# A change to a kernel

A Trainium2 kernel in raw Bass. Each change is traced through the code before it is run; then its result is given, and at the end why.

## The inputs

From the reference program:

~~~python
kernel_name = 'mk_vit_tower_d2_tok_img256_r4_b7e58d'
~~~

The reference program's inputs, by name, type and shape:

~~~text
x: float32 [8, 3, 128, 128]
L0_tok_Wp: float32 [768, 64]
L0_tok_bp: float32 [64]
L0_tok_W1: float32 [2, 64]
L0_tok_b1: float32 [64]
L0_tok_W2: float32 [64, 64]
L0_tok_b2: float32 [64]
L0_attn_gamma: float32 [64]
L0_attn_beta: float32 [64]
L0_attn_Wq: float32 [64, 256]
L0_attn_Wk: float32 [64, 256]
L0_attn_Wv: float32 [64, 256]
L0_attn_Wg: float32 [64, 256]
L0_attn_bg: float32 [256]
L0_attn_Wo: float32 [256, 64]
L0_attn_bo: float32 [64]
L0_ffn_Wr: float32 [64, 64]
L0_ffn_br: float32 [64]
L0_ffn_W1: float32 [64, 64, 128]
L0_ffn_b1: float32 [64, 128]
L0_ffn_W2: float32 [64, 128, 64]
L0_ffn_b2: float32 [64, 64]
L1_attn_W1: float32 [64, 64]
L1_attn_W2: float32 [64, 64]
L1_attn_bias: float32 [64]
L1_attn_memory_weights: float32 [41, 64]
L1_ffn_route_id: int32 [64]
L1_ffn_Wi: float32 [128, 64]
L1_ffn_bi: float32 [128]
L1_ffn_Wr: float32 [2, 16, 128, 128]
L1_ffn_br: float32 [2, 16, 128]
L1_ffn_Ws: float32 [2, 1, 128, 128]
L1_ffn_bs: float32 [2, 1, 128]
L1_ffn_Wo: float32 [64, 128]
L1_ffn_bo: float32 [64]
~~~

## The kernel

This version passes the check below.

~~~python
from contextlib import ExitStack
import concourse.bass as bass
from concourse import mybir
F32 = mybir.dt.float32
F32R = mybir.dt.float32r
BF16 = mybir.dt.bfloat16
I32 = mybir.dt.int32
U32 = mybir.dt.uint32
ALU = mybir.AluOpType
ACT = mybir.ActivationFunctionType
AX = mybir.AxisListType
P = 128
B, CH, IMG, PATCH = 8, 3, 128, 16
NP = IMG // PATCH
T = NP * NP
N = B * T
J = N // P
TJ = T // J
D = 64
HEADS, HC = 8, 32
E, HID = 64, 128
TAPS = 40
PAIRS = TAPS // 2 + 1
NL, NE = 2, 16
EPS = 1e-5
SCALE = 1.0 / (HC ** 0.5) / (T ** 0.5)
KP = CH * PATCH
POS = dict(grid=(3, N), pos_w1=(3, D))
EARLY = dict(ident=(P, P), fold=(P, D), pos_w2=(D + 2, D), gamma=(P, 1), beta=(P, 1),
             bg=(P, HEADS), expert_no=(P, E), off_head=(D, D), part_no=(P, 1), bo_row=(P, D))
LATE = dict(route=(P, T), wr=(D + 1, E), b1_t=(HID, E), b2e=(E, D), w2c=(P, D), mw_t=(P, PAIRS + 1), w1c=(D, D),
            bias_row=(P, D), wi_t=(D, HID), bi=(HID, 1), bs=(HID, NL), ws=(HID, NL * HID), br=(NE, NL * HID),
            wo2_t=(HID, D), bo2_row=(P, D))
KB = CH * PATCH * PATCH // P
PAIR_BANKS = (3, 5, 6, 4, 1, 7)
RING = len(PAIR_BANKS)
FFN_BANKS = (7, 0)
GATE_STEP = 2
TURN_STEP = 2
PEELED = 2
WARM = (0, 0, 0, 0, 0, 0, 0, 0, 0, 0, 0, 0, 0, 0, 0, 0, 0)
def build_tower(nc, I, out):
    with ExitStack() as ctx:
        def sb(name, shape, dt=F32):
            return ctx.enter_context(nc.sbuf_tensor(name, shape, dt))
        def sem(name):
            return ctx.enter_context(nc.semaphore(name))
        bank = [ctx.enter_context(nc.psum_tensor(f"bank{i}", [P, 512], F32)) for i in range(8)]
        gates_dram = nc.dram_tensor("gates_dram", (E, N), F32, kind="Internal")
        pos_table = sb("pos_table", [3, N + D])
        early = sb("early", [P, sum(c for _, c in EARLY.values())])
        late = sb("late", [P, sum(c for _, c in LATE.values())])
        def part(tile, table, name):
            at = 0
            for n, (rows, cols) in table.items():
                if n == name:
                    return tile[0:rows, at:at + cols]
                at += cols
        ident = part(early, EARLY, "ident")
        fold = part(early, EARLY, "fold")
        grid = part(pos_table, POS, "grid")
        pos_w1 = part(pos_table, POS, "pos_w1")
        pos_w2 = part(early, EARLY, "pos_w2")
        gamma = part(early, EARLY, "gamma")
        beta = part(early, EARLY, "beta")
        bg = part(early, EARLY, "bg")
        expert_no = part(early, EARLY, "expert_no")
        off_head = part(early, EARLY, "off_head")
        part_no = part(early, EARLY, "part_no")[0:NE]
        bo_row = part(early, EARLY, "bo_row")
        route = part(late, LATE, "route").bitcast(I32)
        wr = part(late, LATE, "wr")
        b1_t = part(late, LATE, "b1_t")
        b2e = part(late, LATE, "b2e")
        w2c = part(late, LATE, "w2c")
        mw_t = part(late, LATE, "mw_t")
        w1c = part(late, LATE, "w1c")
        bias_row = part(late, LATE, "bias_row")
        wi_t = part(late, LATE, "wi_t")
        bi = part(late, LATE, "bi")
        bs = part(late, LATE, "bs")
        ws = part(late, LATE, "ws")
        br = part(late, LATE, "br").rearrange("e (l o) -> e l o", l=NL)
        wo2_t = part(late, LATE, "wo2_t")
        bo2_row = part(late, LATE, "bo2_row")
        wide = sb("wide", [P, 8 * N])
        patches = wide[:, 0:KB * N].rearrange("p (k n) -> p k n", k=KB)
        wp = sb("wp", [P, KB, D])
        zeros = sb("zeros", [P, N], BF16)
        pos_hid = sb("pos_hid", [D + 2, N])
        room = sb("room", [P, 5 * TJ * D])
        emb_half = room[:, 9 * N:10 * N]
        h0b = sb("h0b", [P, J, D])
        h1 = sb("h1", [P, J, D])
        h2b = sb("h2b", [P, J, D])
        h3b = sb("h3b", [P, J, D])
        h4 = sb("h4", [P, J, D])
        stats = sb("stats", [P, J, 6])
        mean_var = sb("mean_var", [P, J, 2])
        std = sb("std", [P, J])
        rstd = sb("rstd", [P, J])
        eps = sb("eps", [P, 2])
        table_turn = sb("table_turn", [P, 2])
        centred = sb("centred", [P, J, D])
        xn = sb("xn", [P, J, D])
        mn_t = sb("mn_t", [P, 2, P])
        neg_bg = sb("neg_bg", [P, HEADS])
        w_qkvg = sb("w_qkvg", [P, 4, HEADS, D])
        q4 = room[:, 0 * N:2 * N].rearrange("p (l h b) -> p l h b", l=TJ, h=HEADS)
        k4 = room[:, 2 * N:4 * N].rearrange("p (l h b) -> p l h b", l=TJ, h=HEADS)
        v4 = room[:, 4 * N:6 * N].rearrange("p (l h b) -> p l h b", l=TJ, h=HEADS)
        gexp = sb("gexp", [P, HEADS, TJ, B])
        g4 = sb("g4", [P, HEADS, TJ, B])
        vt = room[0:D, 6 * N:10 * N].rearrange("p (l c) -> p l c", l=TJ)
        sm = sb("sm", [D, D])
        sm_max = sb("sm_max", [D, 1])
        sm_bias = sb("sm_bias", [D, 1])
        sm_exp = sb("sm_exp", [D, D])
        sm_sum = sb("sm_sum", [D, 1])
        sm_rec = sb("sm_rec", [D, 1])
        att = sb("att", [D, D])
        att_t = sb("att_t", [D, D])
        o4 = gexp
        wo_diag = sb("wo_diag", [P, HEADS, J * D])
        x2_one = sb("x2_one", [D + 1, N])
        x_ab = sb("x_ab", [P, 2, N], F32R)
        w1_raw = sb("w1_raw", [P, E // 2, HID])
        w1_hl = sb("w1_hl", [P, E, HID], F32R)
        w2e = sb("w2e", [HID, E, D])
        top8 = sb("top8", [P, J, 8])
        top_i = sb("top_i", [P, J, 8], U32)
        top_f = sb("top_f", [P, 2, J])
        gap = sb("gap", [P, J])
        gap_exp = sb("gap_exp", [P, J])
        gate_sum = sb("gate_sum", [P, J])
        gate = sb("gate", [P, 2, J])
        chosen = sb("chosen", [P, 2, J, E])
        comb = sb("comb", [P, J, E])
        gates_sb = room[:, 0:RING * N].rearrange("p (i n) -> p i n", i=RING)
        c_t = room[0:D, 9 * N:10 * N]
        hb = wide[:, 0:4 * N].rearrange("p (u n) -> p u n", u=4)
        prod = wide[:, 4 * N:6 * N].rearrange("p (i n) -> p i n", i=2)
        half = sb("half", [P, N])
        mw_rel = sb("mw_rel", [P, PAIRS])
        wc = sb("wc", [P, PAIRS, D])
        w_total = sb("w_total", [D, D])
        xp = sb("xp", [P, B + N])
        total = sb("total", [D, B])
        route_f = sb("route_f", [P, NP, B])
        route_x = sb("route_x", [P, N])
        mask_t = sb("mask_t", [NE, N])
        wr_t = w1_raw
        ws_t = sb("ws_t", [HID, NL, HID])
        x4_t = room[0:D, 8 * N:9 * N]
        hf = wide[:, 4 * N:7 * N].rearrange("p (l n) -> p l n", l=NL + 1)
        hm = wide[:, 0:4 * N].rearrange("p (u n) -> p u n", u=4)
        dma = {n: sem("dma_" + n) for n in ("pos", "early", "late", "wp", "qkvg", "wo", "w2e", "wr_t", "gates_out", "out")}
        dma_x = [sem(f"dma_x{k}") for k in range(KB // 2)]
        dma_gates = [sem(f"dma_gates{u}") for u in range(RING)]
        dma_w1 = [sem(f"dma_w1_{k}") for k in range(8)]
        zeroed = sem("zeroed")
        pool_step = sem("pool_step")
        dve_step = sem("dve_step")
        act_step = sem("act_step")
        pos_made = sem("pos_made")
        pos_relu = sem("pos_relu")
        emb_made = sem("emb_made")
        emb_kept = sem("emb_kept")
        tok_made = sem("tok_made")
        var_ready = sem("var_ready")
        std_ready = sem("std_ready")
        x_norm = sem("x_norm")
        x1_turned = sem("x1_turned")
        mn_a = sem("mn_a")
        mn_b = sem("mn_b")
        proj_made = sem("proj_made")
        proj_act = sem("proj_act")
        score_made = sem("score_made")
        vt_made = sem("vt_made")
        vt_act = sem("vt_act")
        vt_dve = sem("vt_dve")
        sm_bias_ready = sem("sm_bias_ready")
        sm_exp_ready = sem("sm_exp_ready")
        att_ready = sem("att_ready")
        att_turned = sem("att_turned")
        att_t_ready = sem("att_t_ready")
        o_made = sem("o_made")
        o_gated = sem("o_gated")
        h1_made = sem("h1_made")
        x2_turned = sem("x2_turned")
        x2_kept = sem("x2_kept")
        x_split = sem("x_split")
        x_high = sem("x_high")
        ws_kept = sem("ws_kept")
        logit_made = sem("logit_made")
        table_step = sem("table_step")
        gap_ready = sem("gap_ready")
        gap_exp_ready = sem("gap_exp_ready")
        comb_ready = sem("comb_ready")
        c_turned = sem("c_turned")
        c_kept = sem("c_kept")
        w1_split = sem("w1_split")
        h_made = sem("h_made")
        h_relu = sem("h_relu")
        out_made = sem("out_made")
        prod_ready = sem("prod_ready")
        acc_ready = sem("acc_ready")
        logits_read = sem("logits_read")
        t3_made = sem("t3_made")
        x3_turned = sem("x3_turned")
        xp_top = sem("xp_top")
        xp_low = sem("xp_low")
        total_ready = sem("total_ready")
        wc_ready = sem("wc_ready")
        conv_made = sem("conv_made")
        conv_kept = sem("conv_kept")
        t4_made = sem("t4_made")
        x4_turned = sem("x4_turned")
        x4_kept = sem("x4_kept")
        mask_ready = sem("mask_ready")
        ffn_made = sem("ffn_made")
        ffn_relu = sem("ffn_relu")
        hm_ready = sem("hm_ready")
        hm_used = sem("hm_used")
        t5_made = sem("t5_made")
        h4_ready = sem("h4_ready")
        h_kept = sem("h_kept")
        h1_kept = sem("h1_kept")
        block = ctx.enter_context(nc.Block())
        @block.sync
        def _(sp):
            sp.dma_start(wp[:, :, :], I["wp"]).then_inc(dma["wp"], 16)
            for k in range(KB // 2):
                sp.dma_start(patches[:, 2 * k:2 * k + 2, :], I["patches"][:, 2 * k:2 * k + 2, :]).then_inc(dma_x[k], 16)
            sp.dma_start(early[:, :], I["early"]).then_inc(dma["early"], 16)
            sp.dma_start(w_qkvg[:, :, :, :], I["qkvg"]).then_inc(dma["qkvg"], 16)
            def load_w1(k):
                if k >= 4:
                    sp.wait_ge(w1_split, k - 3)
                for r in range(2):
                    sp.dma_start(w1_raw[r * D:(r + 1) * D, (k % 4) * 8:(k % 4 + 1) * 8, :],
                                 I["w1"][:, 8 * k:8 * k + 8, :]).then_inc(dma_w1[k], 16)
            for k in range(4):
                load_w1(k)
            sp.dma_start(wo_diag[:, :, :], I["wo_diag"]).then_inc(dma["wo"], 16)
            sp.dma_start(late[:, :], I["late"]).then_inc(dma["late"], 16)
            sp.dma_start(w2e[:, :, :], I["w2e"]).then_inc(dma["w2e"], 16)
            for k in range(4, 8):
                load_w1(k)
            def spread(i, u, used):
                if used is not None:
                    sp.wait_ge(prod_ready, used)
                sp.dma_start(gates_sb[:, u, :], gates_dram.ap()[bass.ds(i * 2, 2), :].unsqueeze(1).to_broadcast([2, D, N])).then_inc(dma_gates[u], 16)
            sp.wait_ge(c_kept, 1)
            sp.dma_start(gates_dram.ap(), c_t[:, :]).then_inc(dma["gates_out"], 16)
            sp.wait_ge(dma["gates_out"], 16)
            for i in range(RING):
                spread(i, i, None)
            sp.wait_ge(w1_split, 8)
            sp.dma_start(wr_t[:, :, :], I["wr_t"]).then_inc(dma["wr_t"], 16)
            with sp.Fori(1, E // 2 // RING) as g:
                for u in range(RING):
                    spread(g * RING + u, u, g * RING + (u - RING + 1))
            for i in range(E // 2 // RING * RING, E // 2):
                spread(i, i % RING, i - RING + 1)
            sp.wait_ge(h4_ready, 1)
            sp.dma_start(out, h4[:, :, :]).then_inc(dma["out"], 16)
            sp.wait_ge(dma["out"], 16)
        @block.gpsimd
        def _(pool):
            steps = [0]
            def kept(ins):
                steps[0] += 1
                ins.then_inc(pool_step, 1)
                pool.wait_ge(pool_step, steps[0])
            filled = [0]
            def fill(tile, value):
                filled[0] += 1
                nc.gpsimd.memset(tile, value).then_inc(zeroed, 1)
                pool.wait_ge(zeroed, filled[0])
            fill(zeros[:, :], 0.0)
            fill(pos_hid[D:D + 2, :], 1.0)
            fill(eps[:, 0:1], EPS)
            fill(eps[:, 1:2], EPS * EPS)
            fill(x2_one[D:D + 1, :], 1.0)
            fill(xp[D:P, 0:B], 0.0)
            def split_w1(k):
                es = slice(k * E // 8, (k + 1) * E // 8)
                raw = slice((k % 4) * 8, (k % 4 + 1) * 8)
                pool.wait_ge(dma_w1[k], 32)
                kept(nc.gpsimd.tensor_scalar(w1_hl[:, es, :], w1_raw[:, raw, :], 1.0, 0.0, ALU.mult, ALU.add))
                nc.gpsimd.tensor_tensor(w1_hl[D:P, es, :], w1_raw[D:P, raw, :], w1_hl[D:P, es, :].bitcast(F32),
                                        ALU.subtract).then_inc(w1_split, 1)
                pool.wait_ge(w1_split, k + 1)
            pool.wait_ge(dma["late"], 16)
            kept(nc.gpsimd.tensor_tensor(mw_rel[:, :], mw_t[:, 0:PAIRS], mw_t[:, PAIRS:PAIRS + 1].to_broadcast([P, PAIRS]), ALU.subtract))
            kept(nc.gpsimd.tensor_tensor(wc[:, :, :], mw_rel[:, :].unsqueeze(2).to_broadcast([P, PAIRS, D]),
                                         w2c.unsqueeze(1).to_broadcast([P, PAIRS, D]), ALU.mult))
            kept(nc.gpsimd.tensor_copy(wc[0:D, 0, :], w1c))
            nc.gpsimd.tensor_tensor(w_total[:, :], mw_t[0:D, PAIRS:PAIRS + 1].to_broadcast([D, D]), w2c[0:D],
                                    ALU.mult).then_inc(wc_ready, 1)
            pool.wait_ge(wc_ready, 1)
            for k in range(8):
                split_w1(k)
        @block.scalar
        def _(act):
            A = nc.scalar.activation
            def root(n, scale, which):
                act.wait_ge(var_ready, J * (n + 1))
                A(std[:, :], mean_var[:, :, 1], ACT.Sqrt, bias=eps[:, which:which + 1], scale=scale).then_inc(std_ready, 1)
            def load_table(func, k):
                A(table_turn[:, k:k + 1], eps[:, 0:1], func).then_inc(table_step, 1)
            act.dma_start(pos_table[:, :], I["pos"]).then_inc(dma["pos"], 16)
            act.wait_ge(zeroed, 6)
            load_table(ACT.Sqrt, 0)
            act.wait_ge(pos_made, 1)
            A(pos_hid[0:D, :], bank[3][0:D, :], ACT.Relu).then_inc(pos_relu, 1)
            act.wait_ge(emb_made, 1)
            A(emb_half[:, :], bank[0][:, :], ACT.Copy).then_inc(emb_kept, 1)
            root(0, 1.0 + EPS, 1)
            load_table(ACT.Exp, 1)
            act.wait_ge(x1_turned, 1)
            A(mn_t[:, :, :].rearrange("p q n -> p (q n)"), bank[4][:, 0:2 * P], ACT.Identity, bias=beta, scale=gamma).then_inc(mn_a, 1)
            act.wait_ge(x_norm, 1)
            for h in range(HEADS):
                act.wait_ge(proj_made, 1 + h // 4)
                A(gexp[:, h, :, :].rearrange("p l b -> p (l b)"), bank[6 + h // 4][:, (h % 4) * P:(h % 4 + 1) * P], ACT.Exp,
                  bias=neg_bg[:, h:h + 1], scale=-1.0).then_inc(proj_act, 1)
            for m, dst in enumerate((q4, k4, v4)):
                for r in range(2):
                    act.wait_ge(proj_made, 3 + 2 * m + r)
                    A(dst[:, :, 4 * r:4 * r + 4, :].rearrange("p l h b -> p h l b"),
                      bank[2 * m + r][:, :].rearrange("p (h l b) -> p h l b", h=4, b=B), ACT.Copy).then_inc(proj_act, 1)
            act.wait_ge(sm_bias_ready, 1)
            A(sm_exp[:, :], sm[:, :], ACT.Exp, bias=sm_bias[:, 0:1], scale=SCALE, accum_out=sm_sum[:, 0:1]).then_inc(sm_exp_ready, 1)
            for k in (0, 2):
                act.wait_ge(vt_made, k + 1)
                A(vt[:, 4 * k:4 * k + 4, :].rearrange("p l c -> p (l c)"), bank[1 + k][0:D, :], ACT.Copy).then_inc(vt_act, 1)
            act.wait_ge(table_step, 1)
            load_table(ACT.Sqrt, 0)
            root(1, 1.0, 0)
            act.wait_ge(table_step, 2)
            load_table(ACT.Exp, 1)
            act.wait_ge(x_norm, 2)
            A(h1[:, :, :].rearrange("p j d -> p (j d)"), bank[3][:, 0:J * D], ACT.Copy).then_inc(h1_kept, 1)
            act.wait_ge(x2_turned, 1)
            A(x2_one[0:D, :], bank[4][0:D, :], ACT.Copy).then_inc(x2_kept, 1)
            A(x_ab[0:D, 0, :], bank[4][0:D, :], ACT.Copy).then_inc(x_high, 1)
            act.wait_ge(dma["late"], 16)
            def relu(e, u, pairs_out):
                act.wait_ge(h_made, e + 1)
                if pairs_out is not None:
                    act.wait_ge(out_made, pairs_out)
                A(hb[:, u, :], bank[(0, 2)[u % 2]][:, :], ACT.Relu, bias=b1_t[:, bass.ds(e, 1)]).then_inc(h_relu, 1)
            for e in range(4 * PEELED):
                if e == GATE_STEP:
                    act.wait_ge(gap_ready, 1)
                    A(gap_exp[:, :], gap[:, :], ACT.Exp).then_inc(gap_exp_ready, 1)
                if e == 2 * TURN_STEP + 1:
                    act.wait_ge(c_turned, 1)
                    A(c_t[:, :], bank[1][0:D, :], ACT.Copy).then_inc(c_kept, 1)
                relu(e, e % 4, e // 2 - 1 if e >= 4 else None)
            with act.Fori(PEELED, E // 4) as g:
                for u in range(4):
                    relu(g * 4 + u, u, g * 2 + (u // 2 - 1))
            act.wait_ge(table_step, 3)
            load_table(ACT.Sqrt, 0)
            root(2, 1.0, 0)
            act.wait_ge(x3_turned, 1)
            A(xp[0:D, 0:N], bank[1][0:D, :], ACT.Copy).then_inc(xp_top, 1)
            act.wait_ge(conv_made, 1)
            A(half[:, :], bank[2][:, :], ACT.Copy).then_inc(conv_kept, 1)
            root(3, 1.0, 0)
            act.wait_ge(x4_turned, 1)
            A(x4_t[:, :], bank[5][0:D, :], ACT.Copy).then_inc(x4_kept, 1)
            act.wait_ge(ffn_made, 1)
            A(hf[:, 0, :], bank[6][:, :], ACT.Relu, bias=bi[:, 0:1]).then_inc(ffn_relu, 1)
            for l in range(NL):
                act.wait_ge(hm_used, (l + 1) * NE)
                A(hf[:, l + 1, :], bank[FFN_BANKS[l]][:, :], ACT.Relu, bias=bs[:, l:l + 1]).then_inc(ffn_relu, 1)
        @block.vector
        def _(dve):
            V = nc.vector
            steps = [0]
            def count(ins):
                steps[0] += 1
                ins.then_inc(dve_step, 1)
            def settle():
                dve.wait_ge(dve_step, steps[0])
            def kept(ins):
                count(ins)
                settle()
            def res(b):
                return bank[b][:, 0:J * D].rearrange("p (j d) -> p j d", j=J)
            def keep(n, b, bias, dst):
                V.tensor_tensor(dst[:, :, :], res(b), bias.unsqueeze(1).to_broadcast([P, J, D]), ALU.add).then_inc(h_kept, 1)
            def layer_norm(n, src, dst):
                for j in range(J):
                    count(V.bn_stats(stats[:, j, :], src[:, j, :]))
                settle()
                for j in range(J):
                    V.bn_aggr(mean_var[:, j, :], stats[:, j, :]).then_inc(var_ready, 1)
                dve.wait_ge(var_ready, J * (n + 1))
                kept(V.tensor_tensor(centred[:, :, :], src, mean_var[:, :, 0:1].to_broadcast([P, J, D]), ALU.subtract))
                dve.wait_ge(std_ready, n + 1)
                kept(V.reciprocal(rstd[:, :], std[:, :]))
                V.tensor_tensor(dst, centred[:, :, :], rstd[:, :].unsqueeze(2).to_broadcast([P, J, D]), ALU.mult).then_inc(x_norm, 1)
            dve.wait_ge(dma["early"], 16)
            kept(V.tensor_scalar(neg_bg[:, :], bg, -1.0, None, ALU.mult))
            dve.wait_ge(tok_made, 1)
            layer_norm(0, res(2), xn[:, :, :])
            keep(0, 2, bo_row, h0b)
            dve.wait_ge(proj_act, HEADS)
            kept(V.tensor_scalar(gexp[:, :, :, :], gexp[:, :, :, :], 1.0, None, ALU.add))
            count(V.reciprocal(g4[:, :, :, :], gexp[:, :, :, :]))
            dve.wait_ge(score_made, 1)
            kept(V.tensor_tensor(sm[:, :], bank[0][0:D, 0:D], off_head, ALU.add))
            kept(V.tensor_reduce(sm_max[:, :], sm[:, :], AX.X, ALU.max))
            V.tensor_scalar(sm_bias[:, :], sm_max[:, :], -SCALE, None, ALU.mult).then_inc(sm_bias_ready, 1)
            dve.wait_ge(sm_exp_ready, 1)
            kept(V.reciprocal(sm_rec[:, :], sm_sum[:, :]))
            V.tensor_scalar(att[:, :], sm_exp[:, :], sm_rec[:, 0:1], None, ALU.mult).then_inc(att_ready, 1)
            for k in (1, 3):
                dve.wait_ge(vt_made, k + 1)
                V.tensor_copy(vt[:, 4 * k:4 * k + 4, :].rearrange("p l c -> p (l c)"), bank[1 + k][0:D, :]).then_inc(vt_dve, 1)
            dve.wait_ge(att_turned, 1)
            V.tensor_copy(att_t[:, :], bank[0][0:D, D:2 * D]).then_inc(att_t_ready, 1)
            for k in range(2):
                dve.wait_ge(o_made, k + 1)
                ls = slice(8 * k, 8 * k + 8)
                V.tensor_tensor(o4[:, :, ls, :], bank[(7, 1)[k]][:, :].rearrange("p (l h b) -> p h l b", h=HEADS, b=B),
                                g4[:, :, ls, :], ALU.mult).then_inc(o_gated, 1)
            dve.wait_ge(h1_made, 1)
            dve.wait_ge(x1_turned, 1)
            layer_norm(1, res(3), xn[:, :, :])
            dve.wait_ge(x2_turned, 1)
            kept(V.tensor_copy(x_ab[D:P, 1, :], bank[4][D:P, :]))
            V.tensor_tensor(x_ab[D:P, 0, :], bank[4][D:P, :], x_ab[D:P, 1, :].bitcast(F32), ALU.subtract).then_inc(x_split, 1)
            dve.wait_ge(x2_kept, 1)
            dve.wait_ge(x_high, 1)
            V.tensor_tensor(x_ab[0:D, 1, :], x2_one[0:D, :], x_ab[0:D, 0, :].bitcast(F32), ALU.subtract).then_inc(x_split, 1)
            dve.wait_ge(logit_made, 1)
            for j in range(J):
                count(V.max(top8[:, j, :], bank[7][:, j * E:(j + 1) * E]))
            settle()
            V.tensor_tensor(gap[:, :], top8[:, :, 1], top8[:, :, 0], ALU.subtract).then_inc(gap_ready, 1)
            for j in range(J):
                V.max_index(top_i[:, j, :], top8[:, j, :], bank[7][:, j * E:(j + 1) * E]).then_inc(logits_read, 1)
            dve.wait_ge(logits_read, J)
            kept(V.tensor_copy(top_f[:, :, :].rearrange("p k j -> p j k"), top_i[:, :, 0:2]))
            kept(V.tensor_tensor(chosen[:, :, :, :], top_f[:, :, :].unsqueeze(3).to_broadcast([P, 2, J, E]),
                                 expert_no.unsqueeze(1).unsqueeze(1).to_broadcast([P, 2, J, E]), ALU.is_equal))
            dve.wait_ge(gap_exp_ready, 1)
            kept(V.tensor_scalar(gate_sum[:, :], gap_exp[:, :], 1.0, None, ALU.add))
            kept(V.reciprocal(gate[:, 0, :], gate_sum[:, :]))
            kept(V.tensor_tensor(gate[:, 1, :], gate[:, 0, :], gap_exp[:, :], ALU.mult))
            kept(V.tensor_tensor(chosen[:, :, :, :], chosen[:, :, :, :], gate[:, :, :].unsqueeze(3).to_broadcast([P, 2, J, E]), ALU.mult))
            V.tensor_tensor(comb[:, :, :], chosen[:, 0, :, :], chosen[:, 1, :, :], ALU.add).then_inc(comb_ready, 1)
            def gated(i, u, times, k):
                dve.wait_ge(out_made, i + 1)
                dve.wait_ge(dma_gates[u], times * 16)
                V.tensor_tensor(prod[:, k, :], bank[PAIR_BANKS[u]][:, :], gates_sb[:, u, :], ALU.mult).then_inc(prod_ready, 1)
            def summed(i, k):
                dve.wait_ge(prod_ready, i + 1)
                dve.wait_ge(acc_ready, i)
                V.tensor_tensor(half[:, :], half[:, :], prod[:, k, :], ALU.add).then_inc(acc_ready, 1)
            gated(0, 0, 1, 0)
            dve.wait_ge(prod_ready, 1)
            V.tensor_copy(half[:, :], prod[:, 0, :]).then_inc(acc_ready, 1)
            for i in range(1, RING):
                gated(i, i, 1, i % 2)
                summed(i, i % 2)
            with dve.Fori(1, E // 2 // RING) as g:
                for u in range(RING):
                    gated(g * RING + u, u, g + 1, u % 2)
                    summed(g * RING + u, u % 2)
            for i in range(E // 2 // RING * RING, E // 2):
                gated(i, i % RING, i // RING + 1, i % 2)
                if i < E // 2 - 1:
                    summed(i, i % 2)
            dve.wait_ge(t3_made, 1)
            layer_norm(2, res(0), xn[:, :, :])
            keep(2, 0, bias_row, h2b)
            dve.wait_ge(x3_turned, 1)
            V.tensor_copy(xp[D:P, B:B + N], bank[1][D:P, :]).then_inc(xp_low, 1)
            dve.wait_ge(xp_top, 1)
            V.tensor_reduce(total[:, :], xp[0:D, 0:N].rearrange("p (t b) -> p b t", b=B), AX.X, ALU.add).then_inc(total_ready, 1)
            dve.wait_ge(dma["late"], 16)
            kept(V.tensor_copy(route_f[:, :, :], route.rearrange("p (b y) -> p y b", b=B)))
            kept(V.tensor_copy(route_x[:, :].rearrange("p (y x b) -> p y x b", y=NP, b=B),
                               route_f[:, :, :].unsqueeze(2).to_broadcast([P, NP, NP, B])))
            V.tensor_scalar(mask_t[:, :], route_x[0:NE, :], part_no, None, ALU.is_equal).then_inc(mask_ready, 1)
            V.tensor_tensor(ws_t[:, :, :], ws.rearrange("p (l o) -> p l o", l=NL), ident.unsqueeze(1).to_broadcast([P, NL, P]),
                            ALU.add).then_inc(ws_kept, 1)
            dve.wait_ge(t4_made, 1)
            layer_norm(3, res(3), xn[:, :, :])
            keep(3, 3, bo2_row, h3b)
            for l in range(NL):
                dve.wait_ge(ffn_relu, l + 1)
                for e in range(NE):
                    n = l * NE + e
                    if n >= 4:
                        dve.wait_ge(hm_used, n - 3)
                    V.scalar_tensor_tensor(hm[:, n % 4, :], route_x[:, :], float(e), hf[:, l, :], ALU.is_equal, ALU.mult).then_inc(hm_ready, 1)
            dve.wait_ge(t5_made, 1)
            V.tensor_copy(h4[:, :, :], res(1)).then_inc(h4_ready, 1)
        @block.tensor
        def _(pe):
            mm = nc.tensor.matmul
            def keep_warm(n, b=5):
                for _ in range(n):
                    mm(bank[b][:, :], zeros[:, 0:P], zeros[:, :], start=True, stop=True)
            def turn_twice(dst, made):
                for j in range(J):
                    for r in range(2):
                        last = mm(bank[dst][r * D:(r + 1) * D, j * P:(j + 1) * P], xn[:, j, :], ident, start=True, stop=True)
                last.then_inc(made, 1)
            pe.wait_ge(zeroed, 1)
            keep_warm(WARM[0])
            pe.wait_ge(dma["wp"], 16)
            for k in range(KB):
                if k == 2:
                    pe.wait_ge(dma["pos"], 16)
                    mm(bank[3][0:D, :], pos_w1, grid, start=True, stop=True).then_inc(pos_made, 1)
                if k % 2 == 0:
                    pe.wait_ge(dma_x[k // 2], 16)
                r = k % 2
                last = mm(bank[0][r * D:(r + 1) * D, :], wp[:, k, :], patches[:, k, :], start=(k < 2), stop=(k >= KB - 2))
            last.then_inc(emb_made, 1)
            pe.wait_ge(dma["early"], 16)
            pe.wait_ge(pos_relu, 1)
            pe.wait_ge(zeroed, 2)
            keep_warm(WARM[1])
            pe.wait_ge(emb_kept, 1)
            for j in range(J):
                dst = bank[2][:, j * D:(j + 1) * D]
                mm(dst, pos_hid[:, j * P:(j + 1) * P], pos_w2, start=True, stop=False)
                last = mm(dst, emb_half[:, j * P:(j + 1) * P], fold, start=False, stop=True)
            last.then_inc(tok_made, 1)
            keep_warm(WARM[2])
            pe.wait_ge(x_norm, 1)
            for q in range(2):
                last = nc.tensor.transpose(bank[4][:, q * P:(q + 1) * P], xn[:, 2 * q:2 * q + 2, :].rearrange("p r d -> p (r d)"), ident)
            last.then_inc(x1_turned, 1)
            keep_warm(WARM[3])
            pe.wait_ge(dma["qkvg"], 16)
            pe.wait_ge(mn_a, 1)
            for n, m in enumerate((3, 0, 1, 2)):
                if n == 2:
                    pe.wait_ge(h_kept, 1)
                for h in range(HEADS):
                    for q in range(2):
                        last = mm(bank[2 * m + h // 4][q * D:(q + 1) * D, (h % 4) * P:(h % 4 + 1) * P],
                                  w_qkvg[:, m, h, :], mn_t[:, q, :], start=True, stop=True)
                    if h % 4 == 3:
                        last.then_inc(proj_made, 1)
            pe.wait_ge(proj_act, HEADS + 4)
            for l in range(TJ):
                last = mm(bank[0][0:D, 0:D], q4[:, l, :, :].rearrange("p h b -> p (h b)"),
                          k4[:, l, :, :].rearrange("p h b -> p (h b)"), start=(l == 0), stop=(l == TJ - 1))
            last.then_inc(score_made, 1)
            pe.wait_ge(proj_act, HEADS + 6)
            for l in range(TJ):
                last = nc.tensor.transpose(bank[1 + l // 4][0:D, (l % 4) * P:(l % 4 + 1) * P],
                                           v4[:, l, :, :].rearrange("p h b -> p (h b)"), ident)
                if l % 4 == 3:
                    last.then_inc(vt_made, 1)
            keep_warm(WARM[4])
            pe.wait_ge(att_ready, 1)
            nc.tensor.transpose(bank[0][0:D, D:2 * D], att[:, :], ident[0:D, 0:D]).then_inc(att_turned, 1)
            keep_warm(WARM[5])
            pe.wait_ge(att_t_ready, 1)
            pe.wait_ge(vt_act, 2)
            pe.wait_ge(vt_dve, 2)
            for l in range(TJ):
                last = mm(bank[(7, 1)[l // 8]][:, (l % 8) * D:(l % 8 + 1) * D], vt[:, l, :], att_t[:, :], start=True, stop=True)
                if l % 8 == 7:
                    last.then_inc(o_made, 1)
            def open_with(dst, kept_h):
                mm(bank[dst][:, 0:J * D], ident, kept_h[:, :, :].rearrange("p j d -> p (j d)"), start=True, stop=False)
            open_with(3, h0b)
            pe.wait_ge(dma["wo"], 16)
            keep_warm(WARM[6])
            pe.wait_ge(o_gated, 2)
            for h in range(HEADS):
                last = mm(bank[3][:, 0:J * D], o4[:, h, :, :].rearrange("p l b -> p (l b)"), wo_diag[:, h, :],
                          start=False, stop=(h == HEADS - 1))
            last.then_inc(h1_made, 1)
            keep_warm(WARM[7])
            pe.wait_ge(x_norm, 2)
            turn_twice(4, x2_turned)
            pe.wait_ge(dma["late"], 16)
            keep_warm(WARM[8])
            pe.wait_ge(x2_kept, 1)
            for j in range(J):
                last = mm(bank[7][:, j * E:(j + 1) * E], x2_one[:, j * P:(j + 1) * P], wr, start=True, stop=True)
            last.then_inc(logit_made, 1)
            keep_warm(WARM[9])
            pe.wait_ge(h1_kept, 1)
            pe.wait_ge(x_high, 1)
            pe.wait_ge(x_split, 1)
            def first_layer(e):
                if e % 8 == 0:
                    pe.wait_ge(w1_split, e // 8 + 1)
                if e >= 2:
                    pe.wait_ge(h_relu, e - 1)
                mm(bank[(0, 2)[e % 2]][:, :], w1_hl[:, e, :], x_ab[:, 0, :], start=True, stop=False)
                if e == 0:
                    pe.wait_ge(x_split, 2)
                mm(bank[(0, 2)[e % 2]][:, :], w1_hl[:, e, :], x_ab[:, 1, :], start=False, stop=True).then_inc(h_made, 1)
            def second_layer(i):
                pe.wait_ge(h_relu, 2 * i + 2)
                if i >= RING:
                    pe.wait_ge(prod_ready, i - RING + 1)
                for k in range(2):
                    e = 2 * i + k
                    last = mm(bank[PAIR_BANKS[i % RING]][k * D:(k + 1) * D, :], w2e[:, e, :], hb[:, e % 4, :], start=True, stop=True)
                last.then_inc(out_made, 1)
            pe.wait_ge(dma["w2e"], 16)
            for i in range(E // 2):
                first_layer(2 * i)
                if i == TURN_STEP:
                    pe.wait_ge(comb_ready, 1)
                    for j in range(J):
                        last = nc.tensor.transpose(bank[1][0:D, j * P:(j + 1) * P], comb[:, j, :], ident)
                    last.then_inc(c_turned, 1)
                first_layer(2 * i + 1)
                if i == TURN_STEP + 1:
                    pe.wait_ge(c_kept, 1)
                    pe.wait_ge(logits_read, J)
                if i >= 1:
                    second_layer(i - 1)
            second_layer(E // 2 - 1)
            pe.wait_ge(h_relu, E)
            open_with(0, h1)
            for j in range(J):
                mm(bank[0][:, j * D:(j + 1) * D], c_t[:, j * P:(j + 1) * P], b2e, start=False, stop=False)
            def fold_rows(dst, src, last_part, made=None):
                for j in range(J):
                    last = mm(bank[dst][:, j * D:(j + 1) * D], src[:, j * P:(j + 1) * P], fold, start=False, stop=last_part and j == J - 1)
                if last_part:
                    last.then_inc(made, 1)
            keep_warm(WARM[10], 2)
            pe.wait_ge(acc_ready, E // 2 - 1)
            fold_rows(0, half, False)
            pe.wait_ge(prod_ready, E // 2)
            fold_rows(0, prod[:, 1, :], True, t3_made)
            keep_warm(WARM[11])
            pe.wait_ge(x_norm, 3)
            turn_twice(1, x3_turned)
            keep_warm(WARM[12])
            pe.wait_ge(wc_ready, 1)
            pe.wait_ge(xp_top, 1)
            pe.wait_ge(xp_low, 1)
            for i in range(PAIRS):
                r, lag = i % 2, 2 * i * B
                k = P if i < PAIRS - 1 else D
                if i == 1:
                    pe.wait_ge(total_ready, 1)
                    mm(bank[2][D:P, :].rearrange("p (t b) -> p t b", b=B), w_total[:, :],
                       total[:, :].unsqueeze(1).to_broadcast([D, T, B]), start=True, stop=False)
                last = mm(bank[2][r * D:(r + 1) * D, lag:N], wc[0:k, i, :], xp[0:k, 0:N - lag], start=(i == 0), stop=(i >= PAIRS - 2))
            last.then_inc(conv_made, 1)
            pe.wait_ge(h_kept, 2)
            open_with(3, h2b)
            keep_warm(WARM[13])
            pe.wait_ge(conv_kept, 1)
            fold_rows(3, half, True, t4_made)
            pe.wait_ge(mask_ready, 1)
            for l in range(NL):
                mm(bank[FFN_BANKS[l]][:, :], br[:, l, :], mask_t[:, :], start=True, stop=False)
            keep_warm(WARM[14], 2)
            pe.wait_ge(x_norm, 4)
            for j in range(J):
                last = nc.tensor.transpose(bank[5][0:D, j * P:(j + 1) * P], xn[:, j, :], ident)
            last.then_inc(x4_turned, 1)
            keep_warm(WARM[15], 2)
            pe.wait_ge(x4_kept, 1)
            mm(bank[6][:, :], wi_t, x4_t[:, :], start=True, stop=True).then_inc(ffn_made, 1)
            pe.wait_ge(dma["wr_t"], 16)
            pe.wait_ge(ws_kept, 1)
            for l in range(NL):
                acc = bank[FFN_BANKS[l]][:, :]
                keep_warm(WARM[16], 2)
                pe.wait_ge(ffn_relu, l + 1)
                mm(acc, ws_t[:, l, :], hf[:, l, :], start=False, stop=False)
                for e in range(NE):
                    n = l * NE + e
                    pe.wait_ge(hm_ready, n + 1)
                    last = mm(acc, wr_t[:, n, :], hm[:, n % 4, :], start=False, stop=(e == NE - 1))
                    last.then_inc(hm_used, 1)
            pe.wait_ge(h_kept, 3)
            open_with(1, h3b)
            pe.wait_ge(ffn_relu, NL + 1)
            for j in range(J):
                last = mm(bank[1][:, j * D:(j + 1) * D], hf[:, NL, j * P:(j + 1) * P], wo2_t, start=False, stop=(j == J - 1))
            last.then_inc(t5_made, 1)
def table(names, rows, height=P):
    import numpy as np
    wide = np.zeros((height, sum(c for _, c in names.values())), np.float32)
    at = 0
    for name, (r, c) in names.items():
        wide[0:r, at:at + c] = rows[name]
        at += c
    return wide
def laid_out(x, w):
    import numpy as np
    def twice(a):
        return np.concatenate([a, a])
    def every_row(a, r=P):
        return np.broadcast_to(a.reshape(1, -1), (r, a.size))
    head = np.arange(D) // B
    t = np.arange(N) // B
    last = np.float32(NP - 1)
    c = dict(ident=np.eye(P, dtype=np.float32), fold=twice(np.eye(D, dtype=np.float32)),
             expert_no=every_row(np.arange(E, dtype=np.float32)), part_no=np.arange(P, dtype=np.float32)[:, None],
             off_head=np.where(head[:, None] == head[None, :], 0.0, -1e30).astype(np.float32),
             grid=np.stack([(t // NP).astype(np.float32) / last, (t % NP).astype(np.float32) / last, np.ones(N, np.float32)]))
    c["pos_w1"] = np.concatenate([w["L0_tok_W1"], w["L0_tok_b1"][None]])
    c["pos_w2"] = np.concatenate([w["L0_tok_W2"], w["L0_tok_b2"][None], w["L0_tok_bp"][None]])
    c["gamma"] = twice(w["L0_attn_gamma"])[:, None]
    c["beta"] = twice(w["L0_attn_beta"])[:, None]
    c["bg"] = np.concatenate([w["L0_attn_bg"].reshape(HEADS, HC).T] * J)
    c["bo_row"] = every_row(w["L0_attn_bo"])
    c["route"] = every_row(w["L1_ffn_route_id"]).view(np.float32)
    c["wr"] = np.concatenate([w["L0_ffn_Wr"], w["L0_ffn_br"][None]])
    c["b1_t"] = w["L0_ffn_b1"].T
    c["b2e"] = w["L0_ffn_b2"]
    c["w2c"] = twice(w["L1_attn_W2"])
    mw = w["L1_attn_memory_weights"]
    taps = np.zeros((PAIRS + 1, 2, D), np.float32)
    taps[0:PAIRS - 1] = mw[0:TAPS].reshape(PAIRS - 1, 2, D)
    taps[PAIRS - 1, 0] = mw[TAPS]
    taps[PAIRS, :] = mw[0]
    c["mw_t"] = taps.reshape(PAIRS + 1, P).T
    c["w1c"] = w["L1_attn_W1"]
    c["bias_row"] = every_row(w["L1_attn_bias"])
    c["wi_t"] = w["L1_ffn_Wi"].T
    c["bi"] = w["L1_ffn_bi"][:, None]
    c["bs"] = w["L1_ffn_bs"][:, 0].T
    c["ws"] = w["L1_ffn_Ws"][:, 0].transpose(2, 0, 1).reshape(HID, NL * HID)
    c["br"] = w["L1_ffn_br"].transpose(1, 0, 2).reshape(NE, NL * HID)
    c["wo2_t"] = w["L1_ffn_Wo"].T
    c["bo2_row"] = every_row(w["L1_ffn_bo"])
    qkvg = np.zeros((2, D, 4, HEADS, 2, HC), np.float32)
    for m, n in enumerate("qkvg"):
        for r in range(2):
            qkvg[r, :, m, :, r, :] = w["L0_attn_W" + n].reshape(D, HEADS, HC)
    wo = np.zeros((J, HC, HEADS, J, D), np.float32)
    for j in range(J):
        wo[j, :, :, j, :] = w["L0_attn_Wo"].reshape(HEADS, HC, D).transpose(1, 0, 2)
    patches = x.reshape(B, CH, NP, PATCH, NP, PATCH).transpose(1, 3, 5, 2, 4, 0).reshape(KB, P, N)
    return dict(
        pos=table(POS, c, 3), early=table(EARLY, c), late=table(LATE, c),
        patches=patches.transpose(1, 0, 2), wp=w["L0_tok_Wp"].reshape(KB, P, D).transpose(1, 0, 2),
        qkvg=qkvg.reshape(P, 4, HEADS, D), wo_diag=wo.reshape(P, HEADS, J * D),
        w1=w["L0_ffn_W1"].transpose(1, 0, 2), w2e=w["L0_ffn_W2"].transpose(1, 0, 2),
        wr_t=w["L1_ffn_Wr"].transpose(3, 0, 1, 2).reshape(HID, NL * NE, HID))
def kernel(**inputs):
    import numpy as _np
    import concourse.bacc as _bacc
    from concourse import mybir as _mybir
    from concourse.bass_utils import run_bass_kernel_spmd as _run
    nc = _bacc.Bacc("TRN2", target_bir_lowering=False, num_devices=1)
    arrays, aps = {}, {}
    inputs = {name: _np.asarray(a) for name, a in inputs.items()}
    for name, a in laid_out(inputs.pop("x"), inputs).items():
        a = _np.ascontiguousarray(a)
        arrays[f"in_{name}"] = a
        aps[name] = nc.dram_tensor(f"in_{name}", a.shape, _mybir.dt.from_np(a.dtype), kind="ExternalInput").ap()
    out = nc.dram_tensor("out", (P, J, D), F32, kind="ExternalOutput").ap()
    build_tower(nc, aps, out)
    r = _run(nc, [arrays], core_ids=[0])
    return r.results[0]["out"].reshape(TJ, B, J, D).transpose(1, 2, 0, 3).reshape(B, T, D)
~~~

## The check

Each version is built for the chip and then run in the instruction-level simulator with its race detector on. The run must end, and the outputs must be finite and agree with the reference within bounds. A version can fail by a data race, a semaphore race, a deadlock, NaN or inf, wrong values, a read of memory that it has not written, or a refusal by the build. The simulator fills memory that was never written with NaN and refuses most reads of bytes that still belong to an earlier tile.

## Change 1, to the kernel above

~~~diff
--- before.py
+++ after.py
@@ -34,6 +34,7 @@
 KB = CH * PATCH * PATCH // P
 PAIR_BANKS = (3, 5, 6, 4, 1, 7)
 RING = len(PAIR_BANKS)
+PE_PAIRS = 10
 FFN_BANKS = (7, 0)
 GATE_STEP = 2
 TURN_STEP = 2
@@ -142,7 +143,8 @@
         prod = wide[:, 4 * N:6 * N].rearrange("p (i n) -> p i n", i=2)
         half = sb("half", [P, N])
         mw_rel = sb("mw_rel", [P, PAIRS])
-        wc = sb("wc", [P, PAIRS, D])
+        wc = sb("wc", [P, PE_PAIRS, D])
+        x_taps = prod
         w_total = sb("w_total", [D, D])
         xp = sb("xp", [P, B + N])
         total = sb("total", [D, B])
@@ -212,6 +214,7 @@
         xp_low = sem("xp_low")
         total_ready = sem("total_ready")
         wc_ready = sem("wc_ready")
+        taps_ready = sem("taps_ready")
         conv_made = sem("conv_made")
         conv_kept = sem("conv_kept")
         t4_made = sem("t4_made")
@@ -294,8 +297,8 @@
                 pool.wait_ge(w1_split, k + 1)
             pool.wait_ge(dma["late"], 16)
             kept(nc.gpsimd.tensor_tensor(mw_rel[:, :], mw_t[:, 0:PAIRS], mw_t[:, PAIRS:PAIRS + 1].to_broadcast([P, PAIRS]), ALU.subtract))
-            kept(nc.gpsimd.tensor_tensor(wc[:, :, :], mw_rel[:, :].unsqueeze(2).to_broadcast([P, PAIRS, D]),
-                                         w2c.unsqueeze(1).to_broadcast([P, PAIRS, D]), ALU.mult))
+            kept(nc.gpsimd.tensor_tensor(wc[:, :, :], mw_rel[:, 0:PE_PAIRS].unsqueeze(2).to_broadcast([P, PE_PAIRS, D]),
+                                         w2c.unsqueeze(1).to_broadcast([P, PE_PAIRS, D]), ALU.mult))
             kept(nc.gpsimd.tensor_copy(wc[0:D, 0, :], w1c))
             nc.gpsimd.tensor_tensor(w_total[:, :], mw_t[0:D, PAIRS:PAIRS + 1].to_broadcast([D, D]), w2c[0:D],
                                     ALU.mult).then_inc(wc_ready, 1)
@@ -456,6 +459,13 @@
             kept(V.tensor_tensor(gate[:, 1, :], gate[:, 0, :], gap_exp[:, :], ALU.mult))
             kept(V.tensor_tensor(chosen[:, :, :, :], chosen[:, :, :, :], gate[:, :, :].unsqueeze(3).to_broadcast([P, 2, J, E]), ALU.mult))
             V.tensor_tensor(comb[:, :, :], chosen[:, 0, :, :], chosen[:, 1, :, :], ALU.add).then_inc(comb_ready, 1)
+            dve.wait_ge(dma["late"], 16)
+            kept(V.tensor_copy(route_f[:, :, :], route.rearrange("p (b y) -> p y b", b=B)))
+            kept(V.tensor_copy(route_x[:, :].rearrange("p (y x b) -> p y x b", y=NP, b=B),
+                               route_f[:, :, :].unsqueeze(2).to_broadcast([P, NP, NP, B])))
+            V.tensor_scalar(mask_t[:, :], route_x[0:NE, :], part_no, None, ALU.is_equal).then_inc(mask_ready, 1)
+            V.tensor_tensor(ws_t[:, :, :], ws.rearrange("p (l o) -> p l o", l=NL), ident.unsqueeze(1).to_broadcast([P, NL, P]),
+                            ALU.add).then_inc(ws_kept, 1)
             def gated(i, u, times, k):
                 dve.wait_ge(out_made, i + 1)
                 dve.wait_ge(dma_gates[u], times * 16)
@@ -485,13 +495,17 @@
             V.tensor_copy(xp[D:P, B:B + N], bank[1][D:P, :]).then_inc(xp_low, 1)
             dve.wait_ge(xp_top, 1)
             V.tensor_reduce(total[:, :], xp[0:D, 0:N].rearrange("p (t b) -> p b t", b=B), AX.X, ALU.add).then_inc(total_ready, 1)
-            dve.wait_ge(dma["late"], 16)
-            kept(V.tensor_copy(route_f[:, :, :], route.rearrange("p (b y) -> p y b", b=B)))
-            kept(V.tensor_copy(route_x[:, :].rearrange("p (y x b) -> p y x b", y=NP, b=B),
-                               route_f[:, :, :].unsqueeze(2).to_broadcast([P, NP, NP, B])))
-            V.tensor_scalar(mask_t[:, :], route_x[0:NE, :], part_no, None, ALU.is_equal).then_inc(mask_ready, 1)
-            V.tensor_tensor(ws_t[:, :, :], ws.rearrange("p (l o) -> p l o", l=NL), ident.unsqueeze(1).to_broadcast([P, NL, P]),
-                            ALU.add).then_inc(ws_kept, 1)
+            dve.wait_ge(wc_ready, 1)
+            dve.wait_ge(xp_low, 1)
+            for i in range(PE_PAIRS, PAIRS):
+                rows, lag, r = P if i < PAIRS - 1 else D, 2 * i * B, i % 2
+                sums = x_taps[0:rows, r, lag:N]
+                if i < PE_PAIRS + 2:
+                    V.tensor_scalar(sums, xp[0:rows, 0:N - lag], mw_rel[0:rows, i:i + 1], None, ALU.mult).then_inc(taps_ready, 1)
+                else:
+                    dve.wait_ge(taps_ready, i - PE_PAIRS - 1)
+                    V.scalar_tensor_tensor(sums, xp[0:rows, 0:N - lag], mw_rel[0:rows, i:i + 1], sums, ALU.mult,
+                                           ALU.add).then_inc(taps_ready, 1)
             dve.wait_ge(t4_made, 1)
             layer_norm(3, res(3), xn[:, :, :])
             keep(3, 3, bo2_row, h3b)
@@ -652,14 +666,17 @@
             pe.wait_ge(wc_ready, 1)
             pe.wait_ge(xp_top, 1)
             pe.wait_ge(xp_low, 1)
-            for i in range(PAIRS):
+            for i in range(PE_PAIRS):
                 r, lag = i % 2, 2 * i * B
-                k = P if i < PAIRS - 1 else D
                 if i == 1:
                     pe.wait_ge(total_ready, 1)
                     mm(bank[2][D:P, :].rearrange("p (t b) -> p t b", b=B), w_total[:, :],
                        total[:, :].unsqueeze(1).to_broadcast([D, T, B]), start=True, stop=False)
-                last = mm(bank[2][r * D:(r + 1) * D, lag:N], wc[0:k, i, :], xp[0:k, 0:N - lag], start=(i == 0), stop=(i >= PAIRS - 2))
+                mm(bank[2][r * D:(r + 1) * D, lag:N], wc[:, i, :], xp[:, 0:N - lag], start=(i == 0), stop=False)
+            pe.wait_ge(taps_ready, PAIRS - PE_PAIRS)
+            for i in (PE_PAIRS, PE_PAIRS + 1):
+                r, lag = i % 2, 2 * i * B
+                last = mm(bank[2][r * D:(r + 1) * D, lag:N], w2c, x_taps[:, r, lag:N], start=False, stop=True)
             last.then_inc(conv_made, 1)
             pe.wait_ge(h_kept, 2)
             open_with(3, h2b)
~~~

### Trace

1. Hunks in order.
 - `PE_PAIRS = 10` is added; `PAIRS` is 40//2+1 = 21.
 - `wc` shrinks to [128, 10, 64]. `x_taps = prod` names `wide[:, 4N:6N]`, with N = 512.
 - Semaphore `taps_ready` is added.
 - Pool: the `wc` product covers 10 pairs only. `mw_rel` keeps all 21 columns.
 - DVE: the `route_f`, `route_x`, `mask_t`, `ws_t` block moves from after `total` to after `comb`.
 - DVE: eleven instructions for i = 10..20 write `x_taps`, after waits on `wc_ready` and `xp_low`.
 - PE: the convolution runs i = 0..9 with `wc`, waits `taps_ready` 11, then issues two matmuls with `w2c` into bank 2.

2. Does the algebra hold? Before, pair i added sum over p of `mw_rel[p,i] * w2c[p,d] * xp[p, n-lag]` to rows r*64 of bank 2. Now pairs of one parity are summed first into `x_taps[:, r, :]`, and `w2c` is applied once.
 - i=10: r=0, lag 160, columns 160:512 from xp 0:352.
 - i=15: r=1, lag 240, columns 240:512 from xp 0:272.
 - i=20: r=0, lag 320, rows 0:64 only, columns 320:512 from xp 0:192. The old code used k=64 there as well.
 The column index in `x_taps` is already the output column, so `x_taps[:, r, lag:N]` against `bank[2][..., lag:N]` lines up. PE uses (10, r 0, lag 160) and (11, r 1, lag 176), the same starts as the first writes. The dropped k choice mattered only for i=20, which has left the loop. `wc[0:D,0,:]` is still overwritten with `w1c`. The sums are equal up to rounding.

3. Is any byte of `x_taps` read under this use before it is written? i=10 and i=11 are plain `tensor_scalar` writes of all 128 rows from columns 160 and 176. Each later lag (192, 208, ..., 320) lies inside those ranges. PE reads nothing below 160 or 176, so leftovers of `prod` never enter.

4. Chain on `taps_ready`. The first two instructions bring it to 1 and 2. i=12 waits for 12-10-1 = 1, which is i=10, the previous writer of r=0. i=13 waits for 2, i=11. i=16 waits for 5; the fifth increment is i=14. i=20 waits for 9, i=18. Only DVE increments, and the Trainium skill's PSUM page gives VectorE's queue as strict FIFO, so value v belongs to the v-th instruction. The total is 11, equal to PE's `PAIRS - PE_PAIRS`. Each in-place read therefore has its producer's completion in front of it; the VectorE page of the Trainium skill says that DRAIN alone does not make same-engine read-after-write safe.

5. Inputs of the taps.
 - `mw_rel` is written on Pool under `kept`, and `wc_ready` follows on a later Pool instruction after those waits. DVE waits `wc_ready` 1.
 - `xp[0:64, 0:512]` comes from ACT; `xp_top` is waited before `total`.
 - `xp[64:128, 8:520]` is DVE's own copy, which the new `dve.wait_ge(xp_low, 1)` covers.
 - `xp[64:128, 0:8]` is a Pool memset. Has DVE any order after it? `fill` waits `zeroed` each time before Pool reaches `wc_ready`, so that wait carries it.

6. Earlier owners of `wide[:, 4N:6N]`. `prod[:,1,:]` of pair 31 is read by PE in `fold_rows(0, prod[:, 1, :], True, t3_made)`, and DVE waits `t3_made` before layer norm 2. `prod[:,0,:]` was last read by `summed(30, 0)`, the 31st `acc_ready`; PE waits `E // 2 - 1` = 31 before it reaches `t3_made`. Both halves are free. The two `gated` writes were completed under `prod_ready` 32, which PE waits as well.

7. Later owner: `hf = wide[:, 4N:7N]` covers both tap rows. ACT writes `hf[:,0,:]` after `ffn_made`. That matmul sits on PE after the tap matmuls, and ACT has already waited `conv_made`, attached to the last of them. The skill's TensorE page states that matmuls complete in program order, so i=10's read is covered along with i=11's. DVE's tap writes are ahead through `taps_ready` 11. `hm` is at 0:4N and does not meet the taps.

8. PSUM bank 2. Rows 0:64 start at i=0 with lag 0; rows 64:128 start with the `w_total` matmul over all 512 columns. All later matmuls have start=False and land on set bits. The stop flag now sits on matmuls over columns from 160 or 176; the old form had it on matmuls over columns from 304 or 320, and ACT read the whole bank after `conv_made` there too. The skill says `last_mm` has no effect on the data. ACT's read is ordered by `conv_made`.

9. Operand rules. `tensor_scalar` and `scalar_tensor_tensor` take fp32 SBUF operands starting at partition 0, with a [rows,1] fp32 scalar of matching height. The two SBUF tensor inputs share a quadrant, so the hang condition is absent. Output and second input are the identical access pattern, so no element is written ahead of its own read by a shifted overlap. `w2c` is [128,64] fp32 and the moving operand [128,352] or [128,336] fp32, within one bank. PE waited for `late` earlier.

10. The moved block. Its wait on `dma["late"]` moves with it. Its reads are `late`, `ident`, `part_no`; the last two lie in `early`, waited at the top. `route_f` and `route_x` are settled by `kept`. `mask_t`, `ws_t` and `route_x` are separate tensors with no earlier user. `kept` counts follow program order, and no counted instruction lies inside `Fori`, so the `dve_step` values stay right. Nothing after the old place relied on the removed late wait, as DVE has now made it earlier.

11. Could the waits form a circle? SP issues `late` before its wait on `c_kept`, so the moved block cannot block it. `comb_ready` is incremented ahead of the block. PE waits for taps 11; DVE needs `wc_ready`, `xp_top` and `xp_low`, none depending on the convolution. `total_ready` comes before the taps, and DVE's `t4_made` wait after them. No circle appears.

12. Weighing: no fault was found. The riskiest access is the in-place accumulation in bytes shared by `prod` and `hf`. It is closed by `dve.wait_ge(taps_ready, i - PE_PAIRS - 1)`, by the `t3_made` wait in front, and by `pe.wait_ge(taps_ready, PAIRS - PE_PAIRS)` behind. The forecast is a pass.

Verdict before the run: it passes the check (chance of passing: 93 in 100).

### Result

The version passed the check.

## Why change 1 passed

A near version failed with a data race:

~~~text
RaceCondition: Single-core race (core 0)
READ(xp) without proper synchronization with prior op WRITE(xp) which is DVE instruction #135, but this READ is only synchronized with DVE instructions through #133.
Prior Instruction I-628 : DVE TensorCopy wait:S[x3_turned]>=1 out=[dt.float32@xp_set+33288:[[520, 64], [1, 512]]] in=[dt.float32@bank1_set+32768:[[512, 64], [1, 512]]]  update:S[xp_low]++1
[cut]
~~~

From that version to this one:

~~~diff
--- before.py
+++ after.py
@@ -35,5 +35,5 @@
 PAIR_BANKS = (3, 5, 6, 4, 1, 7)
 RING = len(PAIR_BANKS)
-PE_PAIRS = 9
+PE_PAIRS = 10
 FFN_BANKS = (7, 0)
 GATE_STEP = 2
@@ -497,4 +497,5 @@
             V.tensor_reduce(total[:, :], xp[0:D, 0:N].rearrange("p (t b) -> p b t", b=B), AX.X, ALU.add).then_inc(total_ready, 1)
             dve.wait_ge(wc_ready, 1)
+            dve.wait_ge(xp_low, 1)
             for i in range(PE_PAIRS, PAIRS):
                 rows, lag, r = P if i < PAIRS - 1 else D, 2 * i * B, i % 2
~~~

The easiest place to break was DVE reading its own copy. `V.tensor_copy(xp[D:P, B:B + N], bank[1][D:P, :])` writes the low half of `xp` and increments `xp_low`. The new taps then read `xp[0:rows, 0:N - lag]`, on all 128 partitions for every tap but i=20, which reads 64. `xp_top` covers ACT's half, `wc_ready` covers `mw_rel`, and `dve.wait_ge(xp_low, 1)` covers this copy.

The near version lacks that wait. Its message names the copy, DVE #135, as `WRITE(xp)`, and finds the read synchronized only through #133. The reader is cut off. It is likely the first tap, because the intervening reduction reads only `xp[0:D, 0:N]`. In the original kernel no DVE instruction read the low half; PE did, behind `pe.wait_ge(xp_low, 1)`.

The deciding rule is that a same-engine read after write needs a completion wait or an explicit drain. The message enforces it, and the VectorE page says the per-op DRAIN does not make it safe. That page also measured that one intervening DVE op removed the stale read, and a reduction stands here, so harm from the near version on a chip is not shown.

The change from `PE_PAIRS = 9` to 10 leaves that dependency alone. Within the taps, `dve.wait_ge(taps_ready, i - PE_PAIRS - 1)` orders each in-place sum, and `pe.wait_ge(taps_ready, PAIRS - PE_PAIRS)` waits for all eleven.

The trace in hindsight. The forecast was right. Step 5 decided it: it named the `xp` copy to columns 8:520 and closed it with `dve.wait_ge(xp_low, 1)`, the line whose absence raced. Step 4 closed the in-place chain; recounted, i=12 waits for 1, i=16 for 5, i=20 for 9, and the total is 11. Step 12 called the in-place accumulation the riskiest, while the near run failed at the `xp` read; both were closed. The pass settles for the simulator the reuse of `prod` bytes, the moved route block and the shared `w2c` product. It settles nothing about the chip.

To carry over. When work moves from one engine to another, list each operand's writers again, including the new engine's own earlier instructions. A wait that the old engine held for such a write, or another wait or an explicit drain that covers the write, must be made by the new reader, even when writer and reader now share a queue.
